# A change to a kernel

A Trainium2 kernel in Tile. Each change is traced through the code before it is run; then its result is given, and at the end why.

## The inputs

From the reference program:

~~~python
kernel_name = 'mk_adj_ffn_d2_adj_256_031f82'
~~~

The reference program's inputs, by name, type and shape:

~~~text
x: float32 [32, 512, 256]
adj: int32 [32, 512, 512]
L0_gnn_W: float32 [4, 256, 64]
L0_gnn_a_src: float32 [4, 5, 64]
L0_gnn_a_dst: float32 [4, 5, 64]
L0_gnn_bias: float32 [4, 64]
L0_gnn_ln_gamma: float32 [4, 64]
L0_gnn_ln_beta: float32 [4, 64]
L0_ffn_W_in: float32 [256, 1160]
L0_ffn_conv_w: float32 [640, 4]
L0_ffn_conv_b: float32 [640]
L0_ffn_dt_bias: float32 [8]
L0_ffn_A_log: float32 [8]
L0_ffn_D: float32 [8]
L0_ffn_norm_w: float32 [512]
L0_ffn_W_out: float32 [512, 256]
L0_ffn_W_lin: float32 [256, 256]
L0_ffn_b_lin: float32 [256]
L1_gnn_W: float32 [256, 256]
L1_gnn_a: float32 [512]
L1_ffn_W_ih: float32 [1024, 256]
L1_ffn_W_hh: float32 [1024, 256]
L1_ffn_b_ih: float32 [1024]
L1_ffn_b_hh: float32 [1024]
L1_ffn_W_lin: float32 [2, 256]
L1_ffn_b_lin: float32 [2]
L1_ffn_fw_att: float32 [1, 256]
L1_ffn_bw_att: float32 [1, 256]
~~~

## The kernel

This version passes the check below. Parts that the changes do not touch are left out, as marked.

~~~python
import itertools
from contextlib import ExitStack
import concourse.bass as bass
import concourse.tile as tile
from concourse import mybir
from concourse.masks import make_identity
from concourse._compat import with_exitstack
F32 = mybir.dt.float32
I32 = mybir.dt.int32
BF16 = mybir.dt.bfloat16
U8 = mybir.dt.uint8
AF = mybir.ActivationFunctionType
ALU = mybir.AluOpType
AX = mybir.AxisListType
PSUM = bass.MemoryType.PSUM
DRAM = bass.MemoryType.DRAM
P = 128
N = 512
NT = N // P
D = 256
DK = D // P
H0, HO, T0 = 4, 64, 5
DI, DS, NH, HD = 512, 64, 8, 64
NC = DI // P
DIN = 2 * DI + 2 * DS + NH
# ... lines 26 to 32 stand in the diff
CH = 16
class Consts:
    pass
def setup_consts(nc, const):
    c = Consts()
    c.ident = const.tile([P, P], F32, name="ident")
    make_identity(nc, c.ident)
# ... lines 40 to 42 left out
def rstd_of(nc, small, c, var, n, eps, scale=1.0):
    ve = small.tile([P, n], F32, tag=f"ve{n}", name="ve")
    nc.gpsimd.tensor_scalar(ve, var, scale, eps, ALU.mult, ALU.add)
    rs = small.tile([P, n], F32, tag=f"rs{n}", name="rs")
    nc.gpsimd.tensor_tensor(rs, ve, c.mhalf[:, :n], ALU.pow)
    return rs
def layernorm(nc, small, c, dst, src, n):
    st = small.tile([P, n, 6], F32, tag=f"bnst{n}", name="bnst")
    mv = small.tile([P, n, 2], F32, tag=f"bnmv{n}", name="bnmv")
# ... lines 52 to 54 left out
    rs = rstd_of(nc, small, c, mv[:, :, 1], n, LN_EPS)
    for i in range(n):
        nc.vector.tensor_scalar(
            dst[:, i, :], src[:, i, :], mv[:, i, 0:1], rs[:, i : i + 1], ALU.subtract, ALU.mult
        )
def layers_per_batch(ctx, tc, c, a, X3, odd=None):
    nc = tc.nc
# ... lines 62 to 69 stand in the diff
        t = (pool or wp).tile([P, src.shape[0] // P, cols], F32, name=name)
        nc.sync.dma_start(out=t, in_=src.rearrange("(k p) c -> p k c", p=P))
        return t
    def load_row(src, name):
        t = wp.tile([P, src.shape[1]], F32, name=name)
        nc.sync.dma_start(out=t, in_=src.to_broadcast([P, src.shape[1]]))
        return t
    tri = wp.tile([P, P], F32, name="tri")
    late = wp.tile([P, P], F32, name="late")
    ones = wp.tile([P, P], F32, name="ones")
    nc.gpsimd.memset(ones, 1.0)
    nc.gpsimd.affine_select(
# ... lines 82 to 107 stand in the diff
    wset = setup.enter_context(tc.tile_pool(name="wset", bufs=1))
    w0 = load_k(a.w0, D, "w0")
    w0t = load_k(a.w0t, D, "w0t", wset)
    asrc = load_k(a.asrc, T0, "asrc", wset)
    adst = load_k(a.adst, T0, "adst", wset)
    bias0 = load_row(a.bias0, "bias0")
    gamma = load_row(a.gamma, "gamma")
    beta = load_row(a.beta, "beta")
# ... lines 116 to 122 stand in the diff
    woutt = load_k(a.woutt, DI, "woutt", wset)
    wlin = load_k(a.wlin, D, "wlin", wset)
    blin = load_row(a.blin, "blin")
    w1 = load_k(a.w1, D, "w1")
    w1t = load_k(a.w1t, D, "w1t", wset)
    a1 = load_k(a.a1, 2, "a1", wset)
    def score_weights0(vec, half, name):
        pw = bank(name)
        for k in range(DK):
            for j in range(H0 // 2):
                r0 = half * HO
                n = (k * (H0 // 2) + j) * T0
                nc.tensor.matmul(
                    pw[:, n : n + T0],
                    w0t[r0 : r0 + HO, j, k * P : (k + 1) * P],
                    vec[r0 : r0 + HO, j, :],
                    start=True, stop=True,
                )
        return pw[:, : DK * (H0 // 2) * T0].rearrange("p (k j t) -> p k j t", k=DK, t=T0)
# ... lines 142 to 165 left out
    else:
        sw0 = wp.tile([P, DK, 32 + 4 * H0], F32, name="sw0")
        sw1 = wp.tile([P, DK, 32 + 4], F32, name="sw1")
# ... lines 169 to 182 left out
        for k in range(DK):
            pw = score_weights1(k)
            for to, n, f in ((2, 0, 0.8), (35, 0, 0.8), (0, 1, 0.8), (1, 1, 0.2), (32, 1, 0.8), (33, 1, 0.2), (34, 1, 0.8)):
                nc.vector.tensor_scalar(sw1[:, k, to : to + 1], pw[:, n : n + 1], f, None, ALU.mult)
        sgn0 = wp.tile([3 * H0, 1], F32, name="sgn0")
        nc.vector.memset(sgn0, 1.0)
        nc.vector.memset(sgn0[: 2 * H0], -1.0)
        sgn1 = wp.tile([3, 1], F32, name="sgn1")
        nc.vector.memset(sgn1, 1.0)
        nc.vector.memset(sgn1[:2], -1.0)
        neg1 = wp.tile([P, 1], F32, name="neg1")
        nc.vector.memset(neg1, -1.0)
        neghalf = wp.tile([P, 1], F32, name="neghalf")
        nc.vector.memset(neghalf, -0.5)
        sall = wp.tile([P, nb, H0 + 1, NT], F32, name="sall")
        chk = wp.tile([P, nb], F32, name="chk")
        mall0 = wp.tile([4 * H0, nb], F32, name="mall0")
# ... lines 200 to 205 stand in the diff
    nc.vector.tensor_scalar(convb, convb, 0.5, None, ALU.mult)
    aneg = wp.tile([P, NH], F32, name="aneg")
    nc.scalar.activation(aneg, alog, AF.Exp)
    nc.vector.tensor_scalar(aneg, aneg, -1.0, None, ALU.mult)
    wc = wp.tile([P, NC, D], F32, name="wc")
    for cc in range(NC):
        pw = bank(f"pwc{cc}")
        for k in range(DK):
            nc.tensor.matmul(
                pw[:, :D], woutt[:, k, cc * P : (cc + 1) * P], wlin[:, k, :],
                start=(k == 0), stop=(k == DK - 1),
            )
        nc.vector.tensor_scalar(wc[:, cc, :], pw[:, :D], normw[:, cc, :], None, ALU.mult)
    setup.close()
# ... lines 220 to 225 stand in the diff
            pt = bank(f"p{name}_{k}", pool)
            for i in range(NT):
                nc.tensor.transpose(
                    pt[:, i * P : (i + 1) * P], src[:, i, k * P : (k + 1) * P], c.ident
                )
            nc.scalar.copy(dst[:, k, :], pt)
        return dst
    def project(dst, xT, w, name, pool):
        for j in range(NT // 2):
            pp = bank(f"p{name}_{j}", pool)
            for i in range(2):
                it = 2 * j + i
                for k in range(DK):
                    nc.tensor.matmul(
                        pp[:, i * D : (i + 1) * D], xT[:, k, it * P : (it + 1) * P], w[:, k, :],
                        start=(k == 0), stop=(k == DK - 1),
                    )
            nc.scalar.copy(dst[:, 2 * j : 2 * j + 2, :].rearrange("p i d -> p (i d)"), pp)
    def scores(w, msk, pbc, bias, pool, name):
        for it in range(NT):
# ... lines 246 to 248 left out
    def softmax_T(w, wT, slope, sums, pool, name):
        mx = small.tile([P, NT], F32, tag=f"mx{slope}", name=f"mx{name}")
        for it in range(NT):
# ... lines 252 to 259 left out
        for it in range(NT):
# ... lines 261 to 264 left out
            pt = bank(f"pT{name}_{it}", pool)
# ... lines 266 to 272 left out
    def after0(b, state, x, o, hn):
        of = o.rearrange("p i d -> p (i d)")
# ... lines 275 to 277 left out
        G = NT * H0
        og = o.rearrange("p i (h e) -> p (i h) e", h=H0)
        mean = small.tile([P, G], F32, tag="mean", name=f"mean{b}")
        nc.vector.tensor_reduce(mean, og, AX.X, ALU.add)
        nc.vector.tensor_scalar(mean, mean, 1.0 / HO, None, ALU.mult)
        nc.vector.tensor_tensor(og, og, mean.unsqueeze(2).to_broadcast([P, G, HO]), ALU.subtract)
        yield
        sq = two.tile([P, NT, D], F32, tag="rowa", name=f"sq{b}")
        nc.scalar.activation(sq, o, AF.Square)
        vs = small.tile([P, G], F32, tag="vs", name=f"vs{b}")
        nc.vector.tensor_reduce(vs, sq.rearrange("p i (h e) -> p (i h) e", h=H0), AX.X, ALU.add)
        rs = rstd_of(nc, small, c, vs, G, 1e-6, scale=1.0 / HO)
        nc.vector.tensor_tensor(og, og, rs.unsqueeze(2).to_broadcast([P, G, HO]), ALU.mult)
        nc.gpsimd.tensor_tensor(o, o, gamma.unsqueeze(1).to_broadcast([P, NT, D]), ALU.mult)
        nc.gpsimd.tensor_tensor(x, x, o, ALU.add)
        state["x"] = x
        yield
# ... lines 295 to 301 stand in the diff
        nc.gpsimd.tensor_tensor(x, x, beta.unsqueeze(1).to_broadcast([P, NT, D]), ALU.add)
# ... lines 303 to 309 stand in the diff
        hn = one.tile([P, NT, D], F32, tag="hn", name=f"hn{b}")
        project(hn, xT, w0, f"hn{b}", psa)
        yield
        ed = one.tile([P, N], F32, tag="ed", name=f"ed{b}")
        esn = one.tile([P, NT, H0 * T0], F32, tag="esn", name=f"esn{b}")
        ped = bank(f"ped{b}", psa)
        for k in range(DK):
            nc.tensor.matmul(ped, wad[:, k, :], xT[:, k, :], start=(k == 0), stop=(k == DK - 1))
        nc.scalar.copy(ed, ped)
        pes = bank(f"pes{b}", psa)
        for it in range(NT):
            for k in range(DK):
                nc.tensor.matmul(
                    pes[:, it * P : (it + 1) * P], xT[:, k, it * P : (it + 1) * P], was[:, k, :],
                    start=(k == 0), stop=(k == DK - 1),
                )
        nc.scalar.copy(esn, pes.rearrange("p (i r) -> p i r", i=NT)[:, :, : H0 * T0])
        yield
        sums = small.tile([P, H0, NT], F32, tag="sums", name=f"sums{b}")
        avT = two.tile([P, 2, N], F32, tag="rowa", name=f"avT{b}")
        for h in range(H0):
# ... lines 331 to 343 left out
            pa = bank(f"pav{b}_{h}", psa)
# ... lines 345 to 351 left out
        rinv = small.tile([P, NT, H0], F32, tag="rinv", name=f"rinv{b}")
        nc.vector.reciprocal(rinv, sums.rearrange("p h i -> p i h"))
        o = two.tile([P, NT, D], F32, tag="rowa", name=f"o{b}")
        for j in range(NT // 2):
            pt = bank(f"pavT{b}_{j}", psa)
            for i in range(2):
                it = 2 * j + i
                for hp in range(2):
                    nc.tensor.transpose(
                        pt[:, i * D + hp * P : i * D + (hp + 1) * P],
                        avT[:, hp, it * P : (it + 1) * P], c.ident,
                    )
            nc.vector.tensor_tensor(
                o[:, 2 * j : 2 * j + 2, :].rearrange("p i (h e) -> p (i h) e", h=H0),
                pt.rearrange("p (i e) -> p i e", e=HO),
                rinv[:, 2 * j : 2 * j + 2, :].rearrange("p i h -> p (i h)").unsqueeze(2).to_broadcast([P, 2 * H0, HO]),
                ALU.mult,
            )
        nc.gpsimd.tensor_tensor(o, o, bias0.unsqueeze(1).to_broadcast([P, NT, D]), ALU.add)
        yield
        state["msk1"] = msk1
        yield from after0(b, state, x, o, hn)
    def exponents(gT, sw, sgn, most, n, tag, name):
        pr = bank(f"pr{name}", psa)
        for k in range(DK):
            nc.tensor.matmul(pr[: 32 + 4 * n], sw[:, k, :], gT[:, k, :], start=(k == 0), stop=(k == DK - 1))
        nc.vector.tensor_reduce(most, pr[32 : 32 + 4 * n], AX.X, ALU.max)
        mx = small.tile([3 * n, 1], F32, tag=f"mx{tag}", name=f"mx{name}")
# ... lines 380 to 385 stand in the diff
                pc[:, j * 2 * n : (j + 1) * 2 * n], rows[: 2 * n, j * P : (j + 1) * P], c.ident[: 2 * n, : 2 * n]
# ... lines 387 to 421 stand in the diff
                nc.tensor.matmul(
                    pm[:, i * P : (i + 1) * P], msk[:, i, j * P : (j + 1) * P], identb, start=True, stop=True
                )
            nc.scalar.copy(adjT[:, j, :], pm)
# ... lines 426 to 432 stand in the diff
                it = 2 * j + i
                for k in range(DK):
                    nc.tensor.matmul(
                        pp[:, i * D : (i + 1) * D], xT[:, k, it * P : (it + 1) * P], w0[:, k, :],
                        start=(k == 0), stop=(k == DK - 1),
                    )
            nc.scalar.copy(hn[:, 2 * j : 2 * j + 2, :].rearrange("p i d -> p (i d)"), pp)
# ... lines 440 to 471 stand in the diff
        yield
        state["adjT"] = adjT
# ... lines 474 to 497 stand in the diff
        nc.scalar.activation(ee, ee, AF.Exp)
        u = small.tile([P, NT, NH], F32, tag="u", name=f"u{b}")
        nc.vector.tensor_scalar(u, ee, 2.0, None, ALU.add)
        nc.vector.reciprocal(u, u)
        nc.vector.tensor_tensor(u, u, ee, ALU.mult)
        u2 = small.tile([P, NT, NH], F32, tag="u2", name=f"u2{b}")
        nc.vector.tensor_tensor(u2, u, u, ALU.mult)
        q = small.tile([P, NT, NH], F32, tag="q", name=f"q{b}")
        nc.vector.tensor_scalar(q, u2, 2.0 / 17, None, ALU.mult)
        for m in (15, 13, 11, 9, 7, 5, 3):
            nc.vector.scalar_tensor_tensor(q, q, 2.0 / m, u2, ALU.add, ALU.mult)
# ... lines 509 to 544 stand in the diff
                nc.tensor.matmul(
                    pz, win[:, k, col : col + P], mT[:, k, :], start=(k == 0), stop=(k == DK - 1)
                )
            return pz
        zs = two.tile([P, NC, N], F32, tag="wide", bufs=4 if odd is not None else 3, name=f"zs{b}")
        for cc in range(NC):
            pz = channels(cc * P, f"pz{b}_{cc}")
            th = two.tile([P, N], F32, tag="th", name=f"thz{b}_{cc}")
            nc.scalar.activation(th, pz, AF.Tanh)
            nc.vector.scalar_tensor_tensor(zs[:, cc, :], th, 1.0, pz, ALU.add, ALU.mult)
            yield
        xh = two.tile([P, NC, N], F32, tag="wide", bufs=4 if odd is not None else 3, name=f"xh{b}")
        bT = one.tile([DS, N], F32, tag="bT", name=f"bT{b}")
        cT = one.tile([P, N], F32, tag="cT", name=f"cT{b}")
        for cc in range(NC + 1):
            pz = channels(DI + cc * P, f"px{b}_{cc}")
            acc = two.tile([P, N], F32, tag="acc", name=f"acc{b}_{cc}")
# ... lines 562 to 577 left out
        xdt = two.tile([P, NT, DI], F32, tag="wide", bufs=4 if odd is not None else 3, name=f"xdt{b}")
        for s in range(NT):
            px = bank(f"pxd{b}_{s}")
            for cc in range(NC):
                nc.tensor.transpose(
                    px[:, cc * P : (cc + 1) * P], xh[:, cc, s * P : (s + 1) * P], c.ident
                )
            nc.vector.tensor_tensor(
                xdt[:, s, :].rearrange("p (h e) -> p h e", h=NH),
                px.rearrange("p (h e) -> p h e", h=NH),
                dt[:, s, :].unsqueeze(2).to_broadcast([P, NH, HD]),
                ALU.mult,
            )
        yield
        pbn = bank(f"pbn{b}")
        for i in range(NT - 1):
            nc.tensor.transpose(pbn[:, i * DS : (i + 1) * DS], bT[:, i * P : (i + 1) * P], c.ident[:DS, :DS])
        bn = one.tile([P, NT - 1, 2, DS], F32, tag="bn", name=f"bn{b}")
# ... lines 596 to 633 stand in the diff
            nc.tensor.matmul(
# ... lines 635 to 696 stand in the diff
            nc.tensor.matmul(pss[32 * cc : 32 * (cc + 1), :], ones[:, :32], zs[:, cc, :], start=True, stop=True)
        ssr = one.tile([P, N], F32, tag="ssr", name=f"ssr{b}")
        nc.scalar.copy(ssr, pss)
        pst = bank(f"psc{b}")
        for i in range(NT):
            nc.tensor.matmul(pst[:, i : i + 1], ssr[:, i * P : (i + 1) * P], quart, start=True, stop=True)
        ssc = small.tile([P, NT], F32, tag="ssc", name=f"ssc{b}")
        nc.vector.tensor_copy(ssc, pst[:, :NT])
        rr = rstd_of(nc, small, c, ssc, NT, 1e-5, scale=1.0 / DI)
        yield
        for i in range(NT):
            po = bank(f"po{b}_{i}")
            for cc in range(NC):
                nc.tensor.matmul(
                    po[:, :D], xh[:, cc, i * P : (i + 1) * P], wc[:, cc, :],
                    start=(cc == 0), stop=(cc == NC - 1),
# ... lines 713 to 718 left out
        em = two.tile([P, NT, D], F32, tag="rowa", name=f"em{b}")
# ... lines 720 to 726 left out
    def attention1(b, state):
        x, msk1 = state["x"], state["msk1"]
        xg = two.tile([P, NT, D], F32, tag="rowa", name=f"xg{b}")
        layernorm(nc, small, c, xg, x, NT)
        yield
        gT = transposed(xg, "xT", f"gT{b}", psa)
# ... lines 733 to 736 left out
        for it in range(NT):
# ... lines 738 to 755 left out
        yield from softmax_T(w, qT, 0.2, sum1, psa, f"v{b}")
        rinv1 = small.tile([P, NT], F32, tag="rinv1", name=f"rinv1_{b}")
        nc.vector.reciprocal(rinv1, sum1)
        v = two.tile([P, NT, D], F32, tag="rowa", name=f"ov{b}")
        for it in range(NT):
            po = bank(f"pov{b}_{it}")
            for j in range(NT):
                nc.tensor.matmul(
                    po[:, :D], qT[:, j, it * P : (it + 1) * P], wh[:, j, :],
                    start=(j == 0), stop=(j == NT - 1),
                )
            nc.vector.tensor_scalar(v[:, it, :], po[:, :D], rinv1[:, it : it + 1], None, ALU.mult)
        yield
        yield from after1(b, x, v)
    def plain1(b, state):
        x, adjT = state["x"], state["adjT"]
        xg = two.tile([P, NT, D], F32, tag="rowa", name=f"xg{b}")
        layernorm(nc, small, c, xg, x, NT)
# ... lines 774 to 782 stand in the diff
                it = 2 * j + i
                for k in range(DK):
                    nc.tensor.matmul(
                        pp[:, i * D : (i + 1) * D], gT[:, k, it * P : (it + 1) * P], w1[:, k, :],
                        start=(k == 0), stop=(k == DK - 1),
                    )
            nc.vector.tensor_tensor(
                wb[:, 2 * j : 2 * j + 2, :D], pp.rearrange("p (i d) -> p i d", i=2),
                cols[:, 2 * j : 2 * j + 2, 1:2].to_broadcast([P, 2, D]), ALU.mult,
# ... lines 792 to 805 stand in the diff
            nc.vector.tensor_scalar(sums, po[:, D : D + 1], TINY, None, ALU.max)
            rinv = small.tile([P, 1], F32, tag="rinv1", name=f"rinv1_{b}_{it}")
            nc.vector.reciprocal(rinv, sums)
            nc.vector.tensor_scalar(v[:, it, :], po[:, :D], rinv, None, ALU.mult)
# ... lines 810 to 832 stand in the diff
        nc.vector.tensor_scalar(good, rf, 2.0 * TINY, None, ALU.is_ge)
        nc.vector.scalar_tensor_tensor(good, rf, HUGE, good, ALU.is_le, ALU.mult)
        fine = wp.tile([P, 2], F32, name="fine")
        nc.vector.memset(fine, 1.0)
        nc.vector.tensor_reduce(fine[:, 0:1], good, AX.X, ALU.min)
        nc.vector.tensor_scalar(chk, chk, 0.25 * NT * N, None, ALU.is_equal)
        nc.vector.tensor_reduce(fine[:, 1:2], chk, AX.X, ALU.min)
        nc.vector.tensor_tensor(fine[:, 0:1], fine[:, 0:1], fine[:, 1:2], ALU.mult)
        for most, n in ((mall0, H0), (mall1, 1)):
            pair = wp.tile([4 * n, n], F32, name=f"pair{n}")
            nc.vector.tensor_tensor(pair, c.ident[: 4 * n, 2 * n : 3 * n], c.ident[: 4 * n, 3 * n : 4 * n], ALU.add)
            pf = bank(f"pmost{n}")
            nc.tensor.matmul(pf[:nb, :n], most, pair, start=True, stop=True)
            low = wp.tile([nb, n], F32, name=f"low{n}")
            nc.vector.tensor_scalar(low, pf[:nb, :n], EXP_MAX, None, ALU.is_le)
            nc.vector.tensor_reduce(fine[:nb, 1:2], low, AX.X, ALU.min)
# ... lines 849 to 852 left out
def recurrence(ctx, tc, c, a, X3, out):
    nc = tc.nc
    T = X3.shape[0]
    Q, J = 4, 64
    WA, WB = 3 * J, J + 2
    W = WA + WB
    wp = ctx.enter_context(tc.tile_pool(name="rw", bufs=1))
    xp_ = ctx.enter_context(tc.tile_pool(name="rx", bufs=2))
    st = ctx.enter_context(tc.tile_pool(name="rs", bufs=3))
    ch = ctx.enter_context(tc.tile_pool(name="rc", bufs=2))
    small = ctx.enter_context(tc.tile_pool(name="rsm", bufs=2))
    psg = ctx.enter_context(tc.tile_pool(name="psg", bufs=3, space=PSUM))
    psx = ctx.enter_context(tc.tile_pool(name="psx", bufs=2, space=PSUM))
# ... lines 866 to 911 left out
    one = wp.tile([P, GB], F32, name="one")
# ... lines 913 to 926 left out
    NX = CH // 4
    def normalised(t0, out_):
# ... lines 929 to 945 left out
        def turn(n):
            pt = psx.tile([P, DK, P], F32, tag="px", name=f"pxt{t0}_{n}")
            for k in range(DK):
                nc.tensor.transpose(pt[:, k, :], xs[n][:, k * P : (k + 1) * P], c.ident)
            xT = xp_.tile([P, DK, P], F32, tag=f"xT{n}", name=f"xTr{t0}_{n}")
# ... lines 951 to 953 left out
    def results(t0, hh, gh, pp):
# ... lines 955 to 960 left out
        todo = []
        n = CH // 2
        for s in (slice(0, n), slice(n, CH)):
            r = R[:, t0 + s.start : t0 + s.stop, :]
            pf = pp[:, s.start : s.stop, :]
            pb = pp[:, s.start + 1 : s.stop + 1, :]
            m = gh[:, s, :]
            bc = [P, n, J]
# ... lines 969 to 983 left out
        for (s, e, _), p in zip(PARTS, pg):
# ... lines 985 to 988 left out
        for (s, e, _), p in zip(PARTS, pg):
# ... lines 990 to 1002 left out
    with tc.manual_schedule(engines={mybir.EngineType.PE, mybir.EngineType.DVE, mybir.EngineType.Activation}):
        xT = [None] * NX
# ... lines 1005 to 1014 left out
        pp = ch.tile([P, CH + 1, J], F32, tag="pp", name="pp0")
        nc.vector.memset(pp[:, 0, :], 0.0)
        h = hh = gh = None
        for t in range(T + 1):
            s = t % CH
            last = t == T
            if s == 0 and not last:
# ... lines 1022 to 1025 left out
                if t:
                    xT, nxt = nxt, [None] * NX
                    pp = ch.tile([P, CH + 1, J], F32, tag="pp", name=f"pp{t0}")
# ... lines 1029 to 1089 left out
def kernel_body(ctx: ExitStack, tc: tile.TileContext, a, out):
    nc = tc.nc
    nb = a.x.shape[0]
    const = ctx.enter_context(tc.tile_pool(name="const", bufs=1))
# ... lines 1094 to 1096 left out
    odd = const.tile([1, 1], I32, name="odd")
# ... lines 1098 to 1164 left out
~~~

## The check

Each version is built for the chip and then run in the instruction-level simulator with its race detector on. The run must end, and the outputs must be finite and agree with the reference within bounds. A version can fail by a data race, a semaphore race, a deadlock, NaN or inf, wrong values, a read of memory that it has not written, or a refusal by the build. The simulator fills memory that was never written with NaN and refuses most reads of bytes that still belong to an earlier tile. Tile gives a tile its slot at its first write; tiles of one tag take their slots in the order in which the code first writes them, while other ready work may be reordered; a deadlock over slots is found when the kernel is built.

## Change 1, to the kernel above

~~~diff
--- before.py
+++ after.py
@@ -26,7 +26,6 @@
 NEG = -1.0e9
 LN_EPS = 1e-5
 MIN_F32 = -3.0e38
-LOW = -1.0e30
 TINY, HUGE = 1.0e-25, 1.0e37
 EXP_MAX = 80.0
 GB = 32
@@ -62,8 +61,8 @@
     nb = a.x.shape[0]
     wp = ctx.enter_context(tc.tile_pool(name="wp", bufs=1))
     small = ctx.enter_context(tc.tile_pool(name="small", bufs=3))
-    psa = ctx.enter_context(tc.tile_pool(name="psa", bufs=3, space=PSUM))
-    psr = ctx.enter_context(tc.tile_pool(name="psr", bufs=5, space=PSUM))
+    psa = ctx.enter_context(tc.tile_pool(name="psa", bufs=4, space=PSUM))
+    psr = ctx.enter_context(tc.tile_pool(name="psr", bufs=4, space=PSUM))
     def bank(name, pool=psr):
         return pool.tile([P, 512], F32, tag="bank", name=name)
     def load_k(src, cols, name, pool=None):
@@ -82,26 +81,10 @@
         tri, ones, pattern=[[1, P]], base=0, channel_multiplier=-1, compare_op=ALU.is_ge, fill=0.0,
     )
     nc.vector.tensor_tensor(late, ones, tri, ALU.subtract)
-    masked = wp.tile([P, P], BF16, name="masked")
-    nc.vector.tensor_scalar(masked, late, LOW, None, ALU.mult)
     identb = wp.tile([P, P], BF16, name="identb")
     nc.vector.tensor_copy(identb, c.ident)
     lane = wp.tile([P, 32], F32, name="lane")
     nc.vector.tensor_reduce(lane, c.ident.rearrange("p (i k) -> p k i", k=32), AX.X, ALU.add)
-    low = wp.tile([P, 1], F32, name="low")
-    high = wp.tile([P, 1], F32, name="high")
-    nhigh = wp.tile([P, 1], F32, name="nhigh")
-    nc.vector.tensor_reduce(low, lane[:, :NH], AX.X, ALU.add)
-    nc.vector.tensor_reduce(high, lane[:, NH : 2 * NH], AX.X, ALU.add)
-    nc.vector.tensor_scalar(nhigh, high, -1.0, None, ALU.mult)
-    ofhead = wp.tile([P, NH], F32, name="ofhead")
-    nc.vector.tensor_tensor(ofhead, lane[:, :NH], lane[:, NH : 2 * NH], ALU.add)
-    ofpair = wp.tile([P, NC], F32, name="ofpair")
-    nc.vector.tensor_reduce(ofpair, lane[:, :NH].rearrange("p (c two) -> p c two", two=2), AX.X, ALU.add)
-    odd_ = wp.tile([P, 2], F32, name="odd_")
-    nc.vector.tensor_reduce(odd_, lane[:, :NH].rearrange("p (c two) -> p two c", two=2), AX.X, ALU.add)
-    halves = wp.tile([P, 2, DS], F32, name="halves")
-    nc.vector.tensor_copy(halves, odd_.unsqueeze(2).to_broadcast([P, 2, DS]))
     quart = wp.tile([P, 1], F32, name="quart")
     nc.vector.tensor_copy(quart, lane[:, 0:1])
     setup = ExitStack()
@@ -116,7 +99,8 @@
     win = load_k(a.win, DIN, "win")
     convw = load_k(a.convw, 4, "convw")
     convb = load_k(a.convb, 1, "convb")
-    dtb = load_row(a.dtb, "dtb")
+    dtb = wp.tile([NH, 1], F32, name="dtb")
+    nc.sync.dma_start(out=dtb, in_=a.dtb.rearrange("o h -> h o"))
     alog = load_row(a.alog, "alog")
     dcol = load_k(a.dcol, 1, "dcol")
     normw = load_k(a.normw, 1, "normw", wset)
@@ -200,6 +184,8 @@
         mall1 = wp.tile([4, nb], F32, name="mall1")
     da = wp.tile([P, NT, 32], F32, name="da")
     nc.gpsimd.memset(da, 0.0)
+    came = wp.tile([P, NT - 1, NC, 2, HD], F32, name="came")
+    nc.gpsimd.memset(came, 0.0)
     for k in range(DK):
         nc.vector.tensor_scalar(win[:, k, 0:DI], win[:, k, 0:DI], 0.5, None, ALU.mult)
     nc.vector.tensor_scalar(convw, convw, 0.5, None, ALU.mult)
@@ -220,6 +206,7 @@
     io = ctx.enter_context(tc.tile_pool(name="io", bufs=2))
     one = ctx.enter_context(tc.tile_pool(name="one", bufs=1))
     two = ctx.enter_context(tc.tile_pool(name="two", bufs=2))
+    way = ctx.enter_context(tc.tile_pool(name="way", bufs=2, space=DRAM))
     def transposed(src, tag, name, pool):
         dst = one.tile([P, DK, N], F32, tag=tag, name=name)
         for k in range(DK):
@@ -295,7 +282,7 @@
     def attention0(b, state):
         adj = io.tile([P, NT, N], I32, tag="adj", bufs=1, name=f"adj{b}")
         nc.sync.dma_start(out=adj, in_=a.adj[b].rearrange("(i p) j -> p i j", p=P))
-        x = io.tile([P, NT, D], F32, tag="x", bufs=3, name=f"x{b}")
+        x = io.tile([P, NT, D], F32, tag="x", bufs=4, name=f"x{b}")
         nc.sync.dma_start(out=x, in_=a.x[b].rearrange("(i p) d -> p i d", p=P))
         xn = two.tile([P, NT, D], F32, tag="rowa", name=f"xn{b}")
         layernorm(nc, small, c, xn, x, NT)
@@ -303,7 +290,7 @@
         msk = one.tile([P, T0 + 1, NT, N], U8, tag="msk", name=f"msk{b}")
         for t in range(T0 + 1):
             nc.vector.tensor_scalar(msk[:, t], adj, float(t), None, ALU.is_equal)
-        msk1 = two.tile([P, NT, N], U8, tag="msk1", bufs=3, name=f"msk1_{b}")
+        msk1 = two.tile([P, NT, N], U8, tag="msk1", bufs=4, name=f"msk1_{b}")
         nc.vector.tensor_scalar(msk1, adj, 0.0, None, ALU.is_gt)
         yield
         xT = transposed(xn, "xT", f"xT{b}", psa)
@@ -380,6 +367,8 @@
         nc.vector.tensor_tensor(mx, most[: 3 * n], sgn, ALU.mult)
         rows = one.tile([3 * n, N], F32, tag=f"rows{tag}", name=f"rows{name}")
         nc.scalar.activation(rows, pr[: 3 * n], AF.Exp, bias=mx)
+        line = way.tile([1, n * N], F32, tag=f"line{tag}", name=f"line{name}")
+        nc.scalar.dma_start(out=line.rearrange("o (h l) -> (o h) l", h=n), in_=rows[2 * n :])
         pc = bank(f"pc{name}", psa)
         for j in range(NT):
             nc.tensor.transpose(
@@ -387,35 +376,41 @@
             )
         cols = small.tile([P, NT, 2 * n], F32, tag=f"cols{tag}", name=f"cols{name}")
         nc.vector.tensor_copy(cols.rearrange("p j r -> p (j r)"), pc[:, : NT * 2 * n])
-        return rows, cols
-    def weighted(rows, cols, n, h, adjT, name):
-        pb = bank(f"pb{name}", psa)
-        r = 2 * n + h
-        nc.tensor.matmul(pb, c.ident[: 3 * n, r : r + 1].to_broadcast([3 * n, P]), rows, start=True, stop=True)
-        w = two.tile([P, NT, N], F32, tag="w", name=f"w{name}")
-        for j in range(NT):
-            u = two.tile([P, N], F32, tag="u", name=f"u{name}_{j}")
-            nc.scalar.activation(u, pb, AF.Relu, bias=neg1, scale=cols[:, j, h : h + 1])
-            nc.vector.scalar_tensor_tensor(w[:, j, :], u, 1.0, adjT[:, j, :], ALU.add, ALU.mult)
+        return line, cols
+    def spread(line, h, n, name):
+        rb = two.tile([P, 2, N], F32, tag="rb", name=f"rb{name}")
+        nc.sync.dma_start(
+            out=rb[:, :n, :].rearrange("p h l -> p (h l)"),
+            in_=line[:, h * N : (h + n) * N].to_broadcast([P, n * N]),
+        )
+        return rb[:, :n, :]
+    def weighted(rb, cols, h, j, adjT, name):
+        n = rb.shape[1]
+        w = two.tile([P, 2, N], F32, tag="w", bufs=4, name=f"w{name}_{j}")
+        for k in range(n):
+            nc.scalar.activation(w[:, k, :], rb[:, k, :], AF.Relu, bias=neg1, scale=cols[:, j, h + k : h + k + 1])
+        nc.vector.scalar_tensor_tensor(
+            w[:, :n, :], w[:, :n, :], 1.0, adjT[:, j : j + 1, :].to_broadcast([P, n, N]), ALU.add, ALU.mult
+        )
         return w
     def plain0(b, state):
         adj = io.tile([P, NT, N], I32, tag="adj", bufs=1, name=f"adj{b}")
         nc.sync.dma_start(out=adj, in_=a.adj[b].rearrange("(i p) j -> p i j", p=P))
-        x = io.tile([P, NT, D], F32, tag="x", bufs=3, name=f"x{b}")
+        x = io.tile([P, NT, D], F32, tag="x", bufs=4, name=f"x{b}")
         nc.sync.dma_start(out=x, in_=a.x[b].rearrange("(i p) d -> p i d", p=P))
         xn = two.tile([P, NT, D], F32, tag="rowa", name=f"xn{b}")
         layernorm(nc, small, c, xn, x, NT)
         nc.gpsimd.tensor_tensor(x, x, beta.unsqueeze(1).to_broadcast([P, NT, D]), ALU.add)
         msk = one.tile([P, NT, N], BF16, tag="msk", name=f"msk{b}")
         nc.vector.tensor_scalar(msk, adj, 1.0, None, ALU.is_equal)
-        sq = two.tile([P, NT, N], BF16, tag="w", name=f"sqa{b}")
+        sq = two.tile([P, NT, N], BF16, tag="w", bufs=4, name=f"sqa{b}")
         nc.scalar.activation(sq, adj, AF.Square, bias=neghalf, accum_out=chk[:, b : b + 1])
         yield
         xT = transposed(xn, "xT", f"xT{b}", psa)
         yield
-        rows, cols = exponents(xT, sw0, sgn0, mall0[:, b : b + 1], H0, "0", f"a{b}")
-        yield
-        adjT = two.tile([P, NT, N], U8, tag="adjT", bufs=3, name=f"adjT{b}")
+        line, cols = exponents(xT, sw0, sgn0, mall0[:, b : b + 1], H0, "0", f"a{b}")
+        yield
+        adjT = two.tile([P, NT, N], U8, tag="adjT", bufs=4, name=f"adjT{b}")
         for j in range(NT):
             pm = bank(f"pm{b}_{j}", psa)
             for i in range(NT):
@@ -426,7 +421,7 @@
             if j % 2:
                 yield
         hn = one.tile([P, NT, D], F32, tag="hn", name=f"hn{b}")
-        hb = one.tile([P, NT, H0, HO + 1], F32, tag="hb", name=f"hb{b}")
+        hb = one.tile([P, NT, H0, HO], F32, tag="hb", name=f"hb{b}")
         for j in range(NT // 2):
             pp = bank(f"phn{b}_{j}", psa)
             for i in range(2):
@@ -440,32 +435,65 @@
             for i in range(2):
                 it = 2 * j + i
                 nc.vector.tensor_tensor(
-                    hb[:, it, :, :HO], pp[:, i * D : (i + 1) * D].rearrange("p (h e) -> p h e", h=H0),
+                    hb[:, it], pp[:, i * D : (i + 1) * D].rearrange("p (h e) -> p h e", h=H0),
                     cols[:, it, H0:].unsqueeze(2).to_broadcast([P, H0, HO]), ALU.mult,
                 )
-        nc.vector.tensor_copy(hb[:, :, :, HO], cols[:, :, H0:])
+        yield
+        avT = two.tile([P, 2, N], F32, tag="rowa", name=f"avT{b}")
+        sums = sall[:, b, :H0, :]
+        for q in range(2):
+            rb = spread(line, 2 * q, 2, f"{b}_{q}")
+            pa = bank(f"pav{b}_{q}", psa)
+            psu = bank(f"psu{b}_{q}", psa)
+            for m in range(NT // 2):
+                ws = [weighted(rb, cols, 2 * q, j, adjT, f"{b}_{q}") for j in (2 * m, 2 * m + 1)]
+                yield
+                for t, w in enumerate(ws):
+                    j = 2 * m + t
+                    for k in range(2):
+                        nc.tensor.matmul(
+                            pa[k * HO : (k + 1) * HO, :], hb[:, j, 2 * q + k, :], w[:, k, :],
+                            start=(j == 0), stop=(j == NT - 1),
+                        )
+                for k in range(2):
+                    h = 2 * q + k
+                    for t, w in enumerate(ws):
+                        j, r = 2 * m + t, 32 * (2 * k + t)
+                        nc.tensor.matmul(
+                            psu[r : r + 32, :], cols[:, j, H0 + h : H0 + h + 1].to_broadcast([P, 32]), w[:, k, :],
+                            start=(m == 0), stop=(m == NT // 2 - 1),
+                        )
+                yield
+            nc.scalar.copy(avT[:, q, :], pa)
+            avs = two.tile([P, N], F32, tag="avs", bufs=1, name=f"avs{b}_{q}")
+            nc.scalar.copy(avs, psu)
+            pst = bank(f"psut{b}_{q}", psa)
+            for i in range(NT):
+                nc.tensor.transpose(pst[:, i * P : (i + 1) * P], avs[:, i * P : (i + 1) * P], c.ident)
+            nc.vector.tensor_reduce(
+                sums[:, 2 * q : 2 * q + 2, :],
+                pst.rearrange("p (i k t r) -> p k i t r", i=NT, k=2, t=2)[:, :, :, :, 0], AX.X, ALU.add,
+            )
+            yield
+        nc.vector.tensor_scalar(sums, sums, TINY, None, ALU.max)
+        rinv = small.tile([P, NT, H0], F32, tag="rinv", name=f"rinv{b}")
+        nc.vector.reciprocal(rinv, sums.rearrange("p h i -> p i h"))
         yield
         o = two.tile([P, NT, D], F32, tag="rowa", name=f"o{b}")
-        for h in range(H0):
-            w = weighted(rows, cols, H0, h, adjT, f"{b}_{h}")
-            yield
-            pa = bank(f"pav{b}_{h}", psa)
-            for i in range(NT):
-                for j in range(NT):
-                    nc.tensor.matmul(
-                        pa[:, i * (HO + 1) : (i + 1) * (HO + 1)], w[:, j, i * P : (i + 1) * P], hb[:, j, h, :],
-                        start=(j == 0), stop=(j == NT - 1),
+        for j in range(NT // 2):
+            pt = bank(f"pavT{b}_{j}", psa)
+            for i in range(2):
+                it = 2 * j + i
+                for hp in range(2):
+                    nc.tensor.transpose(
+                        pt[:, i * D + hp * P : i * D + (hp + 1) * P],
+                        avT[:, hp, it * P : (it + 1) * P], c.ident,
                     )
-                if i % 2:
-                    yield
-            pav = pa[:, : NT * (HO + 1)].rearrange("p (i e) -> p i e", i=NT)
-            sums = sall[:, b, h, :]
-            nc.vector.tensor_scalar(sums, pav[:, :, HO], TINY, None, ALU.max)
-            rinv = small.tile([P, NT], F32, tag="rinv", name=f"rinv{b}_{h}")
-            nc.vector.reciprocal(rinv, sums)
             nc.vector.tensor_tensor(
-                o[:, :, h * HO : (h + 1) * HO], pav[:, :, :HO],
-                rinv.unsqueeze(2).to_broadcast([P, NT, HO]), ALU.mult,
+                o[:, 2 * j : 2 * j + 2, :].rearrange("p i (h e) -> p (i h) e", h=H0),
+                pt.rearrange("p (i e) -> p i e", e=HO),
+                rinv[:, 2 * j : 2 * j + 2, :].rearrange("p i h -> p (i h)").unsqueeze(2).to_broadcast([P, 2 * H0, HO]),
+                ALU.mult,
             )
             yield
         nc.gpsimd.tensor_tensor(o, o, bias0.unsqueeze(1).to_broadcast([P, NT, D]), ALU.add)
@@ -474,24 +502,25 @@
         yield from after0(b, state, x, o, hn)
     def mamba(b, state):
         x = state["x"]
-        xm = two.tile([P, NT, D], F32, tag="row", bufs=1, name=f"xm{b}")
+        xm = two.tile([P, NT, D], F32, tag="bc", name=f"xm{b}")
         layernorm(nc, small, c, xm, x, NT)
         nc.gpsimd.tensor_tensor(x, x, blin.unsqueeze(1).to_broadcast([P, NT, D]), ALU.add)
         yield
         mT = transposed(xm, "mT", f"mT{b}", psr)
         yield
         pd = bank(f"pdt{b}")
-        for i in range(NT):
-            for k in range(DK):
-                nc.tensor.matmul(
-                    pd[:, i * NH : (i + 1) * NH], mT[:, k, i * P : (i + 1) * P], win[:, k, DIN - NH :],
-                    start=(k == 0), stop=(k == DK - 1),
-                )
-        raw = small.tile([P, NT, NH], F32, tag="raw", name=f"raw{b}")
-        nc.vector.tensor_tensor(
-            raw, pd[:, : NT * NH].rearrange("p (i h) -> p i h", h=NH),
-            dtb.unsqueeze(1).to_broadcast([P, NT, NH]), ALU.add,
-        )
+        for k in range(DK):
+            nc.tensor.matmul(pd[:NH], win[:, k, DIN - NH :], mT[:, k, :], start=(k == 0), stop=(k == DK - 1))
+        dtr = one.tile([NH, N], F32, tag="ssr", name=f"dtr{b}")
+        nc.scalar.activation(dtr, pd[:NH], AF.Identity, bias=dtb)
+        def columns(rows, name):
+            pt = bank(f"p{name}")
+            for i in range(NT):
+                nc.tensor.transpose(pt[:, i * NH : (i + 1) * NH], rows[:, i * P : (i + 1) * P], c.ident[:NH, :NH])
+            t = small.tile([P, NT, NH], F32, tag=name[:3], name=name)
+            nc.vector.tensor_copy(t.rearrange("p i h -> p (i h)"), pt[:, : NT * NH])
+            return t
+        raw = columns(dtr, f"raw{b}")
         yield
         ee = small.tile([P, NT, NH], F32, tag="ee", name=f"ee{b}")
         nc.vector.scalar_tensor_tensor(ee, raw, -1.0, raw, ALU.mult, ALU.min)
@@ -509,36 +538,29 @@
         nc.vector.scalar_tensor_tensor(q, q, 2.0, u, ALU.add, ALU.mult)
         dt = small.tile([P, NT, NH], F32, tag="dt", name=f"dt{b}")
         nc.vector.scalar_tensor_tensor(dt, raw, 0.0, q, ALU.max, ALU.add)
-        nc.vector.tensor_tensor(
-            da[:, :, : 2 * NH].rearrange("p i (two h) -> p i two h", two=2),
-            dt.unsqueeze(2).to_broadcast([P, NT, 2, NH]),
-            aneg.unsqueeze(1).unsqueeze(1).to_broadcast([P, NT, 2, NH]), ALU.mult,
-        )
+        nc.vector.tensor_tensor(da[:, :, :NH], dt, aneg.unsqueeze(1).to_broadcast([P, NT, NH]), ALU.mult)
         yield
         pcs = bank(f"pcs{b}")
         for i in range(NT):
-            nc.tensor.matmul(pcs[32 * i : 32 * (i + 1), :P], da[:, i, :], tri, start=True, stop=True)
-        lhs = one.tile([P, P], F32, tag="lhs", name=f"lhs{b}")
-        nc.vector.tensor_scalar(lhs, pcs[:, :P], nhigh, low, ALU.mult, ALU.add)
-        rl = one.tile([P, P], F32, tag="rl", name=f"rl{b}")
-        nc.vector.tensor_scalar(rl, pcs[:, :P], low, high, ALU.mult, ALU.add)
-        ec = one.tile([P, P], F32, tag="ec", name=f"ec{b}")
-        nc.scalar.activation(ec, pcs[:, :P], AF.Exp)
+            nc.tensor.matmul(pcs[:32, i * P : (i + 1) * P], da[:, i, :], tri, start=True, stop=True)
+        csr = one.tile([NH, 2, N], F32, tag="csr", name=f"csr{b}")
+        nc.scalar.copy(csr[:, 0, :], pcs[:NH])
+        nc.scalar.activation(csr[:, 1, :], pcs[:NH], AF.Exp)
+        line = way.tile([1, 2 * NH * N], F32, tag="line", name=f"line{b}")
+        nc.scalar.dma_start(out=line.rearrange("o (a h l) -> (o h) a l", a=2, h=NH), in_=csr)
+        cs = columns(csr[:, 0, :], f"cs_{b}")
         pdc = bank(f"pdc{b}")
         nc.tensor.matmul(pdc[:, : NT * NH], late, da[:, :, :NH], start=True, stop=True)
         nc.tensor.matmul(pdc[:, NT * NH : 2 * NT * NH], ones, da[:, :, :NH], start=True, stop=True)
         dec = small.tile([P, 2, NT, NH], F32, tag="dec", name=f"dec{b}")
         nc.scalar.activation(dec.rearrange("p a i h -> p (a i h)"), pdc[:, : 2 * NT * NH], AF.Exp)
         yield
-        rhs = one.tile([P, NH, P], F32, tag="rhs", name=f"rhs{b}")
-        nc.vector.tensor_tensor(
-            rhs, rl.unsqueeze(1).to_broadcast([P, NH, P]), ofhead.unsqueeze(2).to_broadcast([P, NH, P]), ALU.mult
-        )
-        ecp = one.tile([P, NC, P], F32, tag="ecp", name=f"ecp{b}")
-        nc.gpsimd.tensor_tensor(
-            ecp, ec.unsqueeze(1).to_broadcast([P, NC, P]), ofpair.unsqueeze(2).to_broadcast([P, NC, P]), ALU.mult
-        )
-        yield
+        ce = one.tile([P, NC, N - P], F32, tag="ce", name=f"ce{b}")
+        for k in range(2):
+            nc.sync.dma_start(
+                out=ce[k * DS : (k + 1) * DS],
+                in_=line[:, NH * N :].rearrange("o (c two l) -> o c two l", two=2, l=N)[:, :, k, P:].to_broadcast([DS, NC, N - P]),
+            )
         def channels(col, name):
             pz = bank(name)
             for k in range(DK):
@@ -596,38 +618,30 @@
         nc.scalar.copy(
             bn, pbn[:, : (NT - 1) * DS].rearrange("p (i n) -> p i n", n=DS).unsqueeze(2).to_broadcast([P, NT - 1, 2, DS])
         )
-        xdd = one.tile([P, NT - 1, DI], F32, tag="xdd", name=f"xdd{b}")
+        xdd = two.tile([P, NT, DI], F32, tag="wide", bufs=4 if odd is not None else 3, name=f"xdd{b}")
         for i in range(NT - 1):
             nc.gpsimd.tensor_tensor(
                 xdd[:, i, :].rearrange("p (h e) -> p h e", h=NH), xdt[:, i, :].rearrange("p (h e) -> p h e", h=NH),
                 dec[:, 0, i, :].unsqueeze(2).to_broadcast([P, NH, HD]), ALU.mult,
             )
         yield
-        came = one.tile([P, NT - 1, DI], F32, tag="came", name=f"came{b}")
         for i in range(NT - 1):
             pst = bank(f"pst{b}_{i}")
             nc.tensor.matmul(pst, bn[:, i].rearrange("p two n -> p (two n)"), xdd[:, i, :], start=True, stop=True)
-            if i == 0:
-                nc.scalar.copy(came[:, 0, :], pst)
-            else:
-                nc.vector.tensor_tensor(
-                    came[:, i, :].rearrange("p (h e) -> p h e", h=NH),
-                    came[:, i - 1, :].rearrange("p (h e) -> p h e", h=NH),
-                    dec[:, 1, i, :].unsqueeze(2).to_broadcast([P, NH, HD]), ALU.mult,
-                )
-                nc.vector.tensor_tensor(came[:, i, :], came[:, i, :], pst, ALU.add)
+            for k in range(2):
+                r = slice(k * DS, (k + 1) * DS)
+                new = pst[r].rearrange("p (c two e) -> p c two e", two=2, e=HD)[:, :, k, :]
+                if i == 0:
+                    nc.scalar.copy(came[r, 0, :, k, :], new)
+                else:
+                    nc.vector.tensor_tensor(
+                        came[r, i, :, k, :], came[r, i - 1, :, k, :],
+                        dec[r, 1, i, :].rearrange("p (c two) -> p c two", two=2)[:, :, k].unsqueeze(2).to_broadcast([DS, NC, HD]),
+                        ALU.mult,
+                    )
+                    nc.vector.tensor_tensor(came[r, i, :, k, :], came[r, i, :, k, :], new, ALU.add)
             yield
-        ce = one.tile([P, NT - 1, NC, P], F32, tag="ce", name=f"ce{b}")
-        for i in range(1, NT):
-            pe = bank(f"pe{b}_{i}")
-            nc.tensor.matmul(
-                pe, halves[32 * i : 32 * (i + 1)].rearrange("p two n -> p (two n)"),
-                ecp[32 * i : 32 * (i + 1)].rearrange("p c l -> p (c l)"), start=True, stop=True,
-            )
-            nc.vector.tensor_tensor(
-                ce[:, i - 1], pe.rearrange("p (c l) -> p c l", c=NC),
-                cT[:, i * P : (i + 1) * P].unsqueeze(1).to_broadcast([P, NC, P]), ALU.mult,
-            )
+        nc.gpsimd.tensor_tensor(ce, ce, cT[:, P:].unsqueeze(1).to_broadcast([P, NC, N - P]), ALU.mult)
         yield
         pcb = bank(f"pcb{b}")
         for i in range(NT):
@@ -635,62 +649,57 @@
                 pcb[:, i * P : (i + 1) * P], bT[:, i * P : (i + 1) * P], cT[:DS, i * P : (i + 1) * P],
                 start=True, stop=True,
             )
-        def decayed(q, j):
-            g = two.tile([P, 2, 4, P], F32, tag="g", name=f"g{b}_{q}_{j}")
-            pds = [bank(f"pd{b}_{q}_{i}") for i in (2 * j, 2 * j + 1)]
-            for pd in pds:
-                nc.tensor.matmul(pd, identb, masked.unsqueeze(1).to_broadcast([P, 4, P]), start=True, stop=False)
-            for i, pd in zip((2 * j, 2 * j + 1), pds):
-                nc.tensor.matmul(
-                    pd, lhs[32 * i : 32 * (i + 1)],
-                    rhs[32 * i : 32 * (i + 1), 4 * q : 4 * (q + 1), :].rearrange("p h l -> p (h l)"),
-                    start=False, stop=True,
-                )
-            for i, pd in enumerate(pds):
-                nc.scalar.activation(g[:, i].rearrange("p h l -> p (h l)"), pd, AF.Exp)
+        nc.vector.tensor_tensor(
+            pcb.rearrange("p (i l) -> p i l", i=NT), pcb.rearrange("p (i l) -> p i l", i=NT),
+            tri.unsqueeze(1).to_broadcast([P, NT, P]), ALU.mult,
+        )
+        def decayed(cc):
+            bc = two.tile([P, 2, N], F32, tag="bc", name=f"bc{b}_{cc}")
+            nc.sync.dma_start(
+                out=bc.rearrange("p h l -> p (h l)"),
+                in_=line[:, 2 * cc * N : 2 * (cc + 1) * N].to_broadcast([P, 2 * N]),
+            )
+            g = two.tile([P, NT, 2, P], F32, tag="g", name=f"g{b}_{cc}")
+            for i in range(NT):
+                for k in range(2):
+                    nc.scalar.activation(
+                        g[:, i, k, :], bc[:, k, i * P : (i + 1) * P], AF.Relu,
+                        bias=cs[:, i, 2 * cc + k : 2 * cc + k + 1], scale=-1.0,
+                    )
+            nc.scalar.activation(g, g, AF.Exp, scale=-1.0)
             nc.vector.tensor_tensor(
-                g, g,
-                pcb[:, 2 * j * P : 2 * (j + 1) * P].rearrange("p (i l) -> p i l", i=2).unsqueeze(2).to_broadcast([P, 2, 4, P]),
-                ALU.mult,
+                g, g, pcb.rearrange("p (i l) -> p i l", i=NT).unsqueeze(2).to_broadcast([P, NT, 2, P]), ALU.mult
             )
             return g
-        todo = [(q, j) for q in range(2) for j in range(NT // 2)]
         def finish(cc, py):
             y = xh[:, cc, :]
             nc.vector.scalar_tensor_tensor(y, y, dcol[:, cc, :], py, ALU.mult, ALU.add)
             nc.gpsimd.tensor_tensor(y, y, zs[:, cc, :], ALU.mult)
-            nc.scalar.activation(zs[:, cc, :], y, AF.Square)
-        ahead = [decayed(*todo[0])]
-        yield
-        for n, (q, j) in enumerate(todo):
-            if n + 1 < len(todo):
-                ahead.append(decayed(*todo[n + 1]))
+            if cc % 2:
+                nc.scalar.activation(zs[:, cc - 1 : cc + 1, :], xh[:, cc - 1 : cc + 1, :], AF.Square)
+        ahead = [decayed(0)]
+        yield
+        for cc in range(NC):
+            if cc + 1 < NC:
+                ahead.append(decayed(cc + 1))
                 yield
             g = ahead.pop(0)
-            if j == 0:
-                pys = [bank(f"py{b}_{2 * q + m}") for m in range(2)]
-            for i in range(2 * j, 2 * j + 2):
-                for k in range(4):
-                    h, r = 4 * q + k, k % 2
+            py = bank(f"py{b}_{cc}")
+            for i in range(NT):
+                for k in range(2):
+                    h = 2 * cc + k
                     nc.tensor.matmul(
-                        pys[k // 2][r * HD : (r + 1) * HD, i * P : (i + 1) * P],
-                        xdt[:, i, h * HD : (h + 1) * HD], g[:, i - 2 * j, k, :],
+                        py[k * HD : (k + 1) * HD, i * P : (i + 1) * P],
+                        xdt[:, i, h * HD : (h + 1) * HD], g[:, i, k, :],
                         start=(i == 0), stop=False,
                     )
-            for i in range(max(1, 2 * j), 2 * j + 2):
-                for k in range(4):
-                    h, r = 4 * q + k, k % 2
-                    nc.tensor.matmul(
-                        pys[k // 2][r * HD : (r + 1) * HD, i * P : (i + 1) * P],
-                        came[r * DS : (r + 1) * DS, i - 1, h * HD : (h + 1) * HD],
-                        ce[r * DS : (r + 1) * DS, i - 1, h // 2, :],
-                        start=False, stop=(i == NT - 1),
-                    )
+            for i in range(1, NT):
+                nc.tensor.matmul(
+                    py[:, i * P : (i + 1) * P], came[:, i - 1, cc].rearrange("p two e -> p (two e)"), ce[:, cc, (i - 1) * P : i * P],
+                    start=False, stop=(i == NT - 1),
+                )
             yield
-            if j == 0:
-                continue
-            for m, py in enumerate(pys):
-                finish(2 * q + m, py)
+            finish(cc, py)
             yield
         pss = bank(f"pss{b}")
         for cc in range(NC):
@@ -774,9 +783,9 @@
         yield
         gT = transposed(xg, "xT", f"gT{b}", psa)
         yield
-        rows, cols = exponents(gT, sw1, sgn1, mall1[:, b : b + 1], 1, "1", f"v{b}")
-        yield
-        wb = one.tile([P, NT, D + 1], F32, tag="wb", name=f"wb{b}")
+        line, cols = exponents(gT, sw1, sgn1, mall1[:, b : b + 1], 1, "1", f"v{b}")
+        yield
+        wb = one.tile([P, NT, D + 1], F32, tag="hb", name=f"wb{b}")
         for j in range(NT // 2):
             pp = bank(f"pwh{b}_{j}", psa)
             for i in range(2):
@@ -792,14 +801,18 @@
             )
         nc.vector.tensor_copy(wb[:, :, D], cols[:, :, 1])
         yield
-        w = weighted(rows, cols, 1, 0, adjT, f"v{b}")
-        yield
+        rb = spread(line, 0, 1, f"v{b}")
+        ws = []
+        for j in range(NT):
+            ws.append(weighted(rb, cols, 0, j, adjT, f"v{b}"))
+            if j % 2:
+                yield
         v = two.tile([P, NT, D], F32, tag="rowa", name=f"ov{b}")
         for it in range(NT):
             po = bank(f"pov{b}_{it}", psa)
             for j in range(NT):
                 nc.tensor.matmul(
-                    po[:, : D + 1], w[:, j, it * P : (it + 1) * P], wb[:, j, :],
+                    po[:, : D + 1], ws[j][:, 0, it * P : (it + 1) * P], wb[:, j, :],
                     start=(j == 0), stop=(j == NT - 1),
                 )
             sums = sall[:, b, H0, it : it + 1]
@@ -810,23 +823,29 @@
             yield
         yield from after1(b, x, v)
     first, second = (attention0, attention1) if odd is None else (plain0, plain1)
-    STEPS_MAMBA, STEPS_ATT = 28, 50 if odd is None else 36
+    STEPS_MAMBA, STEPS_0, STEPS_1 = 34, 42 if odd is None else 22, 8 if odd is None else 11
+    BEHIND = 0.5
     states = [{} for _ in range(nb)]
-    for b in range(-1, nb + 1):
-        m = mamba(b, states[b]) if 0 <= b < nb else iter(())
-        att = itertools.chain(
-            second(b - 1, states[b - 1]) if b > 0 else (),
-            first(b + 1, states[b + 1]) if b + 1 < nb else (),
-        )
-        n_m = n_att = 0
-        m_on = att_on = True
-        while m_on or att_on:
-            if m_on and (not att_on or n_m * STEPS_ATT <= n_att * STEPS_MAMBA):
-                m_on = next(m, "end") != "end"
-                n_m += m_on
-            else:
-                att_on = next(att, "end") != "end"
-                n_att += att_on
+    def stream(parts):
+        for at, until, make, steps, b in parts:
+            yield at
+            for n, _ in enumerate(make(b, states[b])):
+                yield at + (until - at) * (n + 1) / steps
+            assert n + 1 == steps, (n + 1, steps)
+    share = STEPS_1 / (STEPS_0 + STEPS_1)
+    atts = [(-1.0, -0.5, first, STEPS_0, 0), (-0.5, 0.0, first, STEPS_0, 1)]
+    for b in range(nb):
+        at = b + BEHIND
+        if b:
+            atts.append((at, at + share, second, STEPS_1, b - 1))
+        if b + 2 < nb:
+            atts.append((at + share, at + 1.0, first, STEPS_0, b + 2))
+    atts.append((nb, nb + 0.5, second, STEPS_1, nb - 1))
+    streams = [stream([(b, b + 1, mamba, STEPS_MAMBA, b) for b in range(nb)]), stream(atts)]
+    at = [next(t) for t in streams]
+    while min(at) < 2 * nb:
+        n = at.index(min(at))
+        at[n] = next(streams[n], 2 * nb)
     if odd is not None:
         rf = sall.rearrange("p b h i -> p (b h i)")
         good = wp.tile([P, nb * (H0 + 1) * NT], F32, name="good")
~~~

### Trace

1. Hunks in order.
- `LOW`, `masked`, `low`/`high`/`nhigh`, `ofhead`, `ofpair`, `odd_`, `halves` are removed. The PSUM split changes from 3+5 to 4+4 banks.
- `dtb` becomes an [8,1] column. `came` becomes a persistent, zeroed block-diagonal tile in `wp`.
- A DRAM pool `way` (bufs 2) is added. `x`, `msk1` and `adjT` go to 4 slots.
- `exponents` stores `line`; `spread` and `weighted` read it back as broadcast rows.
- `plain0` accumulates transposed `pa` and row sums `psu`.
- `mamba`: `xm` goes to tag `bc`, `dtr` to `ssr`; `csr`, `line` and `ce` are new; `xdd` moves to tag `wide`; the decay is rebuilt in `decayed(cc)`.
- `plain1`: `wb` shares tag `hb`; four `w` tiles.
- The interleaving loop becomes two streams with asserted step counts.

2. PSUM space. `psa` 4 and `psr` 4, one 2 KiB bank each, make 8 banks, which is all there are. In `plain0`, `pa` and `psu` hold two of the four `psa` banks at once, `pst` is first written only after `psu` is copied, and each then drains through a copy or a reduce. That closes.

3. `psu` accumulation. For k,t in {0,1}, `r = 32 * (2 * k + t)` gives 0, 32, 64, 96: one quadrant per group. `start=(m == 0)` clears only its own quadrant, as the Trainium skill's PSUM page states for trn2. With m=0 then m=1, k=0,t=0 sums j=0 and 2, and t=1 sums j=1 and 3. The `pst` view `(i k t r)` at r=0 reduces over t, giving the sum over all four j. Closed by `AX.X, ALU.add` on a [P,2,4,2] view into [P,2,4].

4. DRAM rows. `rows[2 * n :]` has n rows of 512, and `line` viewed `(o h) l` has the same shape. `spread(line, 2 * q, 2, ...)` reads elements 0–1023, then 1024–2047. For mamba, `csr` is [8,2,512] and the view `(o h) a l` puts the raw cumsum first and its exponential at `NH * N`. The `ce` source is [1,4,384], broadcast to [64,4,384]. The reads follow tracked writes of the same tile, so Tile supplies the waits. Closed.

5. Cumsum. `da[:, :, :NH]` is written and the other columns remain from the memset. `pcs[:32, i * P ...]` is written for i=0..3, so `pcs[:NH]` is wholly written. Repeated `start=True` clears bits, not data. `pd[:NH]` has all 512 columns written before Identity with bias [8,1] reads it. Closed.

6. Decay sign. `Relu` with scale −1 and bias `cs` yields max(cs_s − cs_l, 0); the exponential of its negative is exp(cs_l − cs_s) for l ≥ s. For l < s it yields 1, which the masked `pcb` zeroes through `tri`. The in-place `pcb` product has one PSUM input and one SBUF input, with fp32 output, so it is legal. Values agree.

7. `py` and `came`. For cc=0, i=0, k=0 clears quadrants 0–1 and k=1 clears quadrants 2–3. For i=1..3 the first matmul finds clear bits and overwrites; the 128-row `came` matmul then adds to it. Could the other head leak through the 128-deep contraction? `nc.gpsimd.memset(came, 0.0)` writes both off-diagonal halves, and later writes touch only `came[r, i, :, k, :]`. Closed.

8. Step counts. `plain0`: mask 1, xT 2, exponents 3, `adjT` 5, `hb` 6, two q trips of five gives 16, `rinv` 17, two j trips 19, bias 20, printed `after0` yields 22. This matches `STEPS_0`. The attention constants 42+8 equal the former 50. `mamba` has 33 with one yield per conv trip, before the omitted tails, so 34 is compatible. Parts of the tails are left out; no mismatch shows.

9. Streams. `first` for batches 0 and 1 ends at 0.0, before or at mamba(0). `second(b)` starts at b+1.5, after mamba(b) ends at b+1. At a tie `at.index(min(at))` takes mamba, with `states[0]["x"]` already set. Four `x` slots cover b−1..b+2. Closed.

10. Tag `wide`. Tiles per batch, in first-write order: `zs`, `xh`, `xdt`, and now `xdd`, each with `bufs=4 if odd is not None else 3`. In the plain path there are four slots for four tiles: `xdd` takes slot 3, and the next `zs` needs one of the four released. That drains.

11. The same `mamba` with `odd` None has three slots. Trip b=0: `zs` takes slot 0, `xh` slot 1, `xdt` slot 2. `xdd` is first written by `nc.gpsimd.tensor_tensor(xdd[:, i, :]...` and needs one of them. Can any be free by then?
- `zs` is read in `finish` by `nc.gpsimd.tensor_tensor(y, y, zs[:, cc, :], ALU.mult)`, rewritten by Square, then read by the `pss` matmul.
- `xh` is read in `finish` and by the `po` matmul.
- `xdt` is read by the `py` matmuls, `xdt[:, i, h * HD : (h + 1) * HD]`, up to cc=3.

12. Might the scheduler run those readers early? `finish(0)` reads `py`, which includes matmuls reading `came`. `came` comes from `pst`, and `pst` reads `xdd`. So the last readers of `zs` and `xh` depend on `xdd`. For `xdt`, its last reader uses `g` and `pcb`, not `came`. Taken alone it could run ahead, but it writes `py` for cc=3. Each `py` bank is released only after `finish(cc)`, which needs `came`. `psr` has four banks with `pcb` holding one, and `pst` needs a slot earlier in the order of the shared tag `bank`. `py` banks therefore come after all three `pst` banks, and `pst` is first written by a matmul reading `xdd`. No `py` can get its bank before `xdd` exists, so no slot frees.

13. Was the cycle there before? `xdd` was in pool `one` with its own tag, so three `wide` tiles fitted three slots. The move alone creates the cycle: `xdd` slot → release of `zs`, `xh` or `xdt` → `py` → `pst` → `xdd`.

14. Is the None path built? `odd=None` is the default and selects `attention0, attention1`, and both bodies are maintained by the change; the `odd` flag in `kernel_body` suggests a conditional general path. The calling lines are left out. A slot deadlock is found at build, whichever branch the inputs would take.

15. SBUF growth in the plain path (`w` 16 KiB, `rb` 8, `ce` 6, `wide` 32 as before) is offset by the removed `u`, `rhs`, `lhs`, `ecp` and former `xdd`; the total cannot be formed from the printed lines.

16. Weighing: arithmetic, PSUM groups and DRAM round trips close. The fourth `wide` tile against three slots is certain on every schedule once the attention path is built. The forecast is a slot deadlock at build; the remaining doubt is whether that path is built, and the unformed space total.

Verdict before the run: it deadlocks (chance of passing: 12 in 100).

### Result

The version deadlocked.

~~~text
DeadlockException: Deadlock detected!
Tile x4_27424 (needed by I-27425, InstDMACopy from kernel.py::286) is waiting for a slot of tag 'x' of pool 'io' (bufs=4); all of that tag's slots are held by x0_23720, x1_24313, x2_25174, x3_26299.
Tile g0_2_25251 (needed by I-25252, InstActivation from kernel.py::665) is waiting for a slot of tag 'g' of pool 'two' (bufs=2); all of that tag's slots are held by g0_0_25136, g0_1_25149.
Tile xdd0_25107 (needed by I-25108, InstTensorTensor from kernel.py::623) is waiting for a slot of tag 'wide' of pool 'two' (bufs=3); all of that tag's slots are held by xdt0_25076, xh0_25021, zs0_24996.
Tile w3_1_26564 (needed by I-26565, InstTensorScalarPtr from kernel.py::319) is waiting for a slot of tag 'w' of pool 'two' (bufs=2); all of that tag's slots are held by v0_26161, w3_0_26389.
Tile adj5_28547 (needed by I-28548, InstDMACopy from kernel.py::284) is waiting for a slot of tag 'adj' of pool 'io' (bufs=1); all of that tag's slots are held by adj4_27422.
Tile msk4_27446 (needed by I-27447, InstTensorScalarPtr from kernel.py::292) is waiting for a slot of tag 'msk' of pool 'one' (bufs=1); all of that tag's slots are held by msk3_26321.
Tile msk1_4_27453 (needed by I-27454, InstTensorScalarPtr from kernel.py::294) is waiting for a slot of tag 'msk1' of pool 'two' (bufs=4); all of that tag's slots are held by msk1_0_23749, msk1_1_24342, msk1_2_25203, msk1_3_26328.
If the tiles on a line above must be live at the same time, raise bufs= for their tag or give some of them another tag.
  line 1180, in kernel: with _tile.TileContext(nc) as tc:
~~~

## Trying a fix

Steps 10 to 13 found it: `xdd0` is the fourth tile of tag 'wide', whose three slots hold `zs0`, `xh0`, `xdt0`. The waits of `g0_2`, `x4` and the others follow from it. `xdd` must leave 'wide' without adding SBUF; per-chunk tiles fit tag `acc`.

~~~diff
--- before.py
+++ after.py
@@ -619,14 +619,13 @@
             bn, pbn[:, : (NT - 1) * DS].rearrange("p (i n) -> p i n", n=DS).unsqueeze(2).to_broadcast([P, NT - 1, 2, DS])
         )
-        xdd = two.tile([P, NT, DI], F32, tag="wide", bufs=4 if odd is not None else 3, name=f"xdd{b}")
+        yield
         for i in range(NT - 1):
+            xdd = two.tile([P, DI], F32, tag="acc", name=f"xdd{b}_{i}")
             nc.gpsimd.tensor_tensor(
-                xdd[:, i, :].rearrange("p (h e) -> p h e", h=NH), xdt[:, i, :].rearrange("p (h e) -> p h e", h=NH),
+                xdd.rearrange("p (h e) -> p h e", h=NH), xdt[:, i, :].rearrange("p (h e) -> p h e", h=NH),
                 dec[:, 0, i, :].unsqueeze(2).to_broadcast([P, NH, HD]), ALU.mult,
             )
-        yield
-        for i in range(NT - 1):
             pst = bank(f"pst{b}_{i}")
-            nc.tensor.matmul(pst, bn[:, i].rearrange("p two n -> p (two n)"), xdd[:, i, :], start=True, stop=True)
+            nc.tensor.matmul(pst, bn[:, i].rearrange("p two n -> p (two n)"), xdd, start=True, stop=True)
             for k in range(2):
                 r = slice(k * DS, (k + 1) * DS)
~~~

`wide` keeps three tiles for three slots. Each `xdd` chunk has the 2 KiB shape of `acc`, is read by one matmul and then frees its slot, so no cycle forms and no space is added. The yields are unchanged, so the asserted 34 holds. Left are the omitted lines that read `acc`, likely done by then, and an SBUF total or second fault that the deadlock may have hidden. Chance of passing: 77 in 100.

The patched version passed the check.

The run confirms that the slot cycle is gone and that the yields still meet the asserted 34; the patched version was not run on a chip. The patch cures the fault and gives up the shared `wide` slot and some lead, since chunk 2 waits for chunk 0's matmul. "`xdd` must leave 'wide' without adding SBUF" is too strong: a tag of its own, as before the change, would also break the cycle. "likely done by then" guessed at left-out lines.

## Why change 1 failed

Tiles of one tag share its `bufs` slots, and a slot is freed only after its tile's last use; the check's own text says that a tile gets its slot at its first write. With `odd` None the tag allows three. Before the change `xdd` had its own tag in pool `one`, so three `wide` tiles met three slots.

On a chip. The build stops while the instructions are being ordered, so no program exists and nothing reaches a chip.

The trace in hindsight. Steps 11 to 13 decided it, and they hold.

False: step 15, "SBUF growth in the plain path (`w` 16 KiB, `rb` 8, `ce` 6". `w` was already 4 × 512 × 4 × 2 bytes = 16 KiB, and `ce` already 3 × 4 × 128 × 4 bytes = 6 KiB; of these three tags only `rb`, 8 KiB, is new. False for the same reason: step 1, "`csr`, `line` and `ce` are new"; the removed line `ce = one.tile([P, NT - 1, NC, P], F32, tag="ce"` shows that `ce` was there, and its shape, its filling and its reads changed. False for the last batch: step 9, "`second(b)` starts at b+1.5"; `atts.append((nb, nb + 0.5, second, STEPS_1, nb - 1))` starts it at `nb`, which is b+1, where the tie goes to `mamba`, so the order still holds.

Step 14 rested on left-out calling lines; the result settles that the general path is built. Step 8 rested on left-out tails for `mamba` and the attention path; the pass of the patched version, with the same constants and asserts, supports its counts.

To carry over. When a change moves a tile into another tile group's tag, count the tiles of that tag that are live together against `bufs` on each branch that sets it, and follow whether the last use of every holder depends on the new tile; one holder that is freed without it is enough to give it a slot.
